# Attention probability transposes moved from the tensor engine to DMA transposes on the sync queue, with a longer pipeline lag, re-homed FFN strip loads and six early projection groups

A Trainium2 kernel in raw Bass for eight cores, reviewed for correctness before it was run.

## The reference

~~~python
import numpy as np
import jax
import jax.numpy as jnp
def _softmax(x, axis=-1):
    return jax.nn.softmax(x, axis=axis)
def _gelu(x):
    return jax.nn.gelu(x, approximate=True)
def _silu(x):
    return jax.nn.silu(x)
def _sigmoid(x):
    return jax.nn.sigmoid(x)
def _layernorm(x, axis=-1, eps=1e-5):
    m = jnp.mean(x, axis=axis, keepdims=True)
    v = jnp.var(x, axis=axis, keepdims=True)
    return (x - m) / jnp.sqrt(v + eps)
def _scatter_add(tgt, idx, src, axis=0):
    return tgt.at[idx].add(src)
def _segment_sum(src, seg, n):
    return jax.ops.segment_sum(src, seg, n)
kernel_name = 'mk_sandwich_d1_jaxref_2048_fb4429'
def setup_inputs(seed: int = 0):
    np.random.seed(seed)
    _w = jnp.asarray
    def _L0_attn_setup():
        import jax, jax.numpy as jnp
        import numpy as np
        DIM = 2048
        HEADS = 32
        WINDOW = 8
        B = 4
        N = 197
        def _local_mask(w, n):
            i = jnp.arange(n)[:, None]
            j = jnp.arange(n)[None, :]
            d = jnp.abs(i - j).astype(jnp.float32)
            in_win = (j >= i - w) & (j < i + w)
            return jnp.where(in_win, (w - d / 2.0) / w, 0.0)
        key = jax.random.key(seed)
        k1, k2, k3, k4 = jax.random.split(key, 4)
        x = jax.random.normal(k1, (B, N, DIM), dtype=jnp.float32)
        qkv_w = jax.random.normal(k2, (3 * DIM, DIM), dtype=jnp.float32) * 0.02
        proj_w = jax.random.normal(k3, (DIM, DIM), dtype=jnp.float32) * 0.02
        proj_b = jax.random.normal(k4, (DIM,), dtype=jnp.float32) * 0.02
        return {'x': x, 'qkv_w': qkv_w, 'proj_w': proj_w, 'proj_b': proj_b}
    _L0_attn_in = _L0_attn_setup()
    def _L0_ffn_setup():
        import jax, jax.numpy as jnp
        import numpy as np
        D_IN = 2048
        D_OUT = 2048
        EPS = 1e-05
        key = jax.random.key(seed)
        k_x, k_w = jax.random.split(key)
        x = jax.random.normal(k_x, (8, 2048, D_IN), dtype=jnp.float32)
        weight = jax.random.normal(k_w, (D_OUT, D_IN), dtype=jnp.float32)
        gamma = jnp.ones((D_OUT,), dtype=jnp.float32)
        beta = jnp.zeros((D_OUT,), dtype=jnp.float32)
        ln_weight = jnp.ones((D_IN,), dtype=jnp.float32)
        ln_bias = jnp.zeros((D_IN,), dtype=jnp.float32)
        return {'x': x, 'weight': weight, 'gamma': gamma, 'beta': beta, 'ln_weight': ln_weight, 'ln_bias': ln_bias}
    _L0_ffn_in = _L0_ffn_setup()
    _d = {
        "L0_attn_x": _L0_attn_in["x"],
        "L0_attn_qkv_w": _L0_attn_in["qkv_w"],
        "L0_attn_proj_w": _L0_attn_in["proj_w"],
        "L0_attn_proj_b": _L0_attn_in["proj_b"],
        "L0_ffn_weight": _L0_ffn_in["weight"],
        "L0_ffn_gamma": _L0_ffn_in["gamma"],
        "L0_ffn_beta": _L0_ffn_in["beta"],
        "L0_ffn_ln_weight": _L0_ffn_in["ln_weight"],
        "L0_ffn_ln_bias": _L0_ffn_in["ln_bias"],
    }
    _x0 = _d["L0_attn_x"]
    _d["L0_attn_x"] = jax.random.normal(jax.random.fold_in(jax.random.key(seed), 1), (1, 8192, 2048), dtype=_x0.dtype)
    del _x0
    return _d
def reference(L0_attn_x, L0_attn_qkv_w, L0_attn_proj_w, L0_attn_proj_b, L0_ffn_weight, L0_ffn_gamma, L0_ffn_beta, L0_ffn_ln_weight, L0_ffn_ln_bias):
    def _L0_attn_ref(x, qkv_w, proj_w, proj_b):
        import jax, jax.numpy as jnp
        import numpy as np
        DIM = 2048
        HEADS = 32
        WINDOW = 8
        B = 4
        N = 197
        def _local_mask(w, n):
            i = jnp.arange(n)[:, None]
            j = jnp.arange(n)[None, :]
            d = jnp.abs(i - j).astype(jnp.float32)
            in_win = (j >= i - w) & (j < i + w)
            return jnp.where(in_win, (w - d / 2.0) / w, 0.0)
        Bb, Nn, C = x.shape
        H = HEADS
        hd = C // H
        scale = hd ** (-0.5)
        qkv = (x @ qkv_w.T).reshape(Bb, Nn, 3, H, hd).transpose(2, 0, 3, 1, 4)
        q, k, v = (qkv[0], qkv[1], qkv[2])
        attn = jnp.einsum('bhnd,bhmd->bhnm', q, k) * scale
        m = _local_mask(WINDOW, Nn)
        attn = jnp.where(m != 0.0, attn * m, -jnp.inf)
        attn = jax.nn.softmax(attn, axis=-1)
        out = jnp.einsum('bhnm,bhmd->bhnd', attn, v)
        out = out.transpose(0, 2, 1, 3).reshape(Bb, Nn, C)
        return out @ proj_w.T + proj_b
    def _L0_ffn_ref(x, weight, gamma, beta, ln_weight, ln_bias):
        import jax, jax.numpy as jnp
        import numpy as np
        D_IN = 2048
        D_OUT = 2048
        EPS = 1e-05
        mean = jnp.mean(x, axis=-1, keepdims=True)
        var = jnp.mean(jnp.square(x - mean), axis=-1, keepdims=True)
        xn = (x - mean) * jax.lax.rsqrt(var + EPS) * ln_weight + ln_bias
        quant_w = jnp.sign(weight)
        scale = jnp.max(jnp.abs(weight))
        out = jnp.einsum('bsk,ok->bso', xn, quant_w)
        return out * scale * gamma + beta
    x = L0_attn_x
    x = x + _layernorm(_L0_attn_ref(_layernorm(x, axis=-1), L0_attn_qkv_w, L0_attn_proj_w, L0_attn_proj_b), axis=-1)
    x = x + _layernorm(_L0_ffn_ref(_layernorm(x, axis=-1), L0_ffn_weight, L0_ffn_gamma, L0_ffn_beta, L0_ffn_ln_weight, L0_ffn_ln_bias), axis=-1)
    return x
~~~

## The kernel before

This version passed the check below.

Parts that the change does not touch are left out, as marked.

~~~python
import numpy as np
import ml_dtypes
import concourse.bass as bass
import concourse.mybir as mybir
from concourse.bass_utils import run_bass_kernel_spmd
F32 = mybir.dt.float32
BF16 = mybir.dt.bfloat16
FP8 = mybir.dt.float8e4
U8 = mybir.dt.uint8
AF = mybir.ActivationFunctionType
ALU = mybir.AluOpType
AX = mybir.AxisListType
D = 2048
HD = 64
NCORES = 8
OWN = 1024
HALO = 8
NT = 8
TOK = OWN + 2 * HALO
KWIN = 144
KG = 347
SW = NT * KWIN
PSTEP = 5 * 128
NEG = -1.0e30
EPS = 1e-5
SEQ = 8192
NB = 512
HALFW = 8 * NB
FULLW = 16 * NB
VROW = 8 * 128
V_ITEMS = ([(0, vt) for vt in range(8)] + [(0, 8)] + [(1, vt) for vt in range(8)]
           + [(2, vt) for vt in range(8)] + [(2, 8)] + [(3, vt) for vt in range(8)])
STEPS = 64
LAG_S = 3
LAG_T = LAG_S + 3
QUERIES = 2 * KWIN
ACT_APPLIES = (0, 5, 7)
LEAD = 1
FFN0 = 1 + NT - LEAD
SLOTS = FFN0 + NT
NBANK = 6
HS = 1024
ATT_STRIPS = 27
class Count:
    def __init__(self, nc, name):
        self.sem = nc.alloc_semaphore(name)
# ... lines 47 to 51 left out
def build_program():
    nc = bass.Bass("TRN2", target_bir_lowering=False)
    x_hbm = nc.dram_tensor("x_shard", [OWN + 2 * HALO, D], F32, kind="ExternalInput").ap()
    qk_strips = nc.dram_tensor("qk_strips", [32, 128, 16, 128], F32, kind="ExternalInput").ap()
    v_w = nc.dram_tensor("v_w", [4, 128, FULLW], F32, kind="ExternalInput").ap()
    proj_wt = nc.dram_tensor("proj_wt", [4, 128, FULLW], F32, kind="ExternalInput").ap()
    ffn_wt = nc.dram_tensor("ffn_wt", [D, D], F32, kind="ExternalInput").ap()
    bias_bc = nc.dram_tensor("bias_bc", [3, 128, D], F32, kind="ExternalInput").ap()
    lnwb_bc = nc.dram_tensor("lnwb_bc", [2, 128, D], BF16, kind="ExternalInput").ap()
    masks = nc.dram_tensor("masks", [2, 128, SW], BF16, kind="ExternalInput").ap()
    ident_in = nc.dram_tensor("ident", [128, 128], BF16, kind="ExternalInput").ap()
    y_hbm = nc.dram_tensor("y_scratch", [OWN, D], F32, kind="Internal").ap()
    sc_scr = nc.dram_tensor("sc_scr", [1], F32, kind="Internal").ap()
    out_hbm = nc.dram_tensor("out", [OWN, D], F32, kind="ExternalOutput").ap()
    def sem(name):
        return nc.alloc_semaphore(name)
    base = (nc.sbuf_base + 63) // 64 * 64
    at_small = base
    at_attn = at_small + 2624
    at_lnp = at_attn + 32 * OWN
    at_wp = at_lnp + 8192
    at_lnT = at_wp + 32768
    at_v = at_lnT + 32 * TOK
    at_f = at_v + 16 * VROW * 2
    size_f = 69760
    nc.alloc_sbuf_tensor("arena", [128, at_f + size_f - nc.sbuf_base], U8)
    def place(name, cols, dtype, at, rows=128):
        return nc.alloc_sbuf_tensor_at(name, [rows, cols], dtype, offset=at)
    ident = place("identb", 128, BF16, at_small)
    rolled = place("rolledb", 128, BF16, at_small + 256)
    tst = place("tst", NT * 16, F32, at_small + 512)
    amaxc = place("amaxc", 32, F32, at_small + 1024)
    bnst = place("bnst", 9 * 24, F32, at_small + 1152)
    mv = place("mv", 9 * 4, F32, at_small + 2016)
    soft = place("soft", 48, F32, at_small + 2176)
    scalev = place("scalev", 1, F32, at_small + 2368)
    colmax = place("colmax", 1, F32, at_small + 2400)
    srow = place("srow", 1, F32, at_small + 2432, rows=1)
    epsv = place("epsv", 1, F32, at_small + 2464)
    eps2 = place("eps2", 1, F32, at_small + 2496)
    attnT = place("attnT", 16 * OWN, BF16, at_attn)
    vwbf = place("vwbf", 2 * FULLW, BF16, at_attn)
    projb = place("projb", D, F32, at_lnp)
    warm = place("warm", 1, F32, at_small + 2592)
    fin = place("fin", 16, F32, at_small + 2528)
    Wp = place("Wp", 4 * FULLW, BF16, at_wp)
    xbuf = place("xbuf", 3 * D, F32, at_wp)
    xbuf3 = place("xbuf3", D, F32, at_f)
    xbuf4 = place("xbuf4", D, F32, at_f + 40960)
    xhalo = place("xhalo", D, F32, at_f + 51840, rows=2 * HALO)
    lnbf = place("lnbf", 2 * D, BF16, at_wp + 24576)
    lnT = place("lnT", 16 * TOK, BF16, at_lnT)
    VTOK = place("VTOK", 16 * VROW, BF16, at_v)
    Wf = place("Wf", 16 * VROW * 2, FP8, at_v)
    fwstage = place("fwstage", 2 * HS, F32, at_f)
    wbf = place("wbf", 4 * D, BF16, at_f + 8192)
    Vt = place("Vt", 16 * 4 * 128, BF16, at_f + 24576)
    KTz = place("KTz", 4 * TOK, BF16, at_f + 40960)
    pstrip = place("pstrip", 2 * PSTEP, BF16, at_f + 49280)
    vhal = place("vhal", NB, F32, at_f + 60032, rows=64)
    QT = place("QT", 2 * OWN, BF16, at_f + 51840)
    tstrip = place("tstrip", 12 * KWIN, F32, at_f + 55936)
    ptbuf = place("ptbuf", 8 * 128, BF16, at_f + 62848)
    ptail = place("ptail", 2 * 64, BF16, at_f + 64896)
    maskm = place("maskm", SW, BF16, at_f + 65152)
    maskb = place("maskb", SW, BF16, at_f + 67456)
    lnw = place("lnw", D, BF16, at_f + 8192)
    lnb = place("lnb", D, BF16, at_f + 12288)
    ymid = place("ymid", D, F32, at_f + 49152)
    junk = place("junk", D, BF16, at_f + 65536)
    xre = place("xre", D, F32, at_f + 16384)
    abuf = place("abuf", 3 * D, F32, at_f + 24576)
    xnb = place("xnb", 2 * D, BF16, at_f + 57344)
    gam = place("gam", D, F32, at_wp)
    bet = place("bet", D, F32, at_wp + 8192)
    fbuf = place("fbuf", 3 * D, F32, at_wp + 16384)
    ybuf = place("ybuf", 2 * D, F32, at_wp + 40960)
    attnT3 = attnT[:].rearrange("p (k c) -> p k c", c=OWN)
    lnT3 = lnT[:].rearrange("p (k c) -> p k c", c=TOK)
    VTOK4 = VTOK[:].rearrange("p (h t c) -> p h t c", t=8, c=128)
    Vt4 = Vt[:].rearrange("p (h s c) -> p h s c", s=4, c=128)
    banks = [nc.alloc_psum_tensor(f"bank{i}", [128, NB], F32) for i in range(8)]
    vbanks = banks[0:4]
    tpx = [banks[4][:].bitcast(BF16), banks[5][:].bitcast(BF16)]
    qkbanks = banks[0:3]
    sbanks = banks[3:5]
    tbank = banks[5][:].bitcast(BF16)
    obank = banks[6]
    mbanks = [banks[7], banks[2], banks[0], banks[1], banks[3], banks[4]]
    tpe = [banks[5][:].bitcast(BF16), banks[6][:].bitcast(BF16)]
    ident_in_sem = sem("ident_in")
    consts = sem("consts")
    var_ready = sem("x_var_ready")
    padded = sem("padded")
    x_in = [sem(f"x_in{u}") for u in range(9)]
    rstd_ready = sem("x_rstd_ready")
# ... lines 148 to 167 left out
    def x_applied(u):
        count = len([i for i in range(u + 1) if (i in ACT_APPLIES) == (u in ACT_APPLIES)])
        return (applied_s if u in ACT_APPLIES else applied_v), count
    def ls(u):
# ... lines 172 to 186 left out
    def v_evacuated(n):
        count = len([i for i in range(n + 1) if v_by_dve(i) == v_by_dve(n)])
        return (v_evv if v_by_dve(n) else v_evs), count
    groups = [(0, 8, 512), (1, 0, KG), (1, KG, KG), (0, 520, 512), (1, 2 * KG, TOK - 2 * KG)]
# ... lines 191 to 203 left out
    recip = sem("recip")
    normed = sem("normed")
    p_tr = sem("p_transposed")
    p_ev = sem("p_evacuated")
    o_mm = sem("o_mm")
    o_evv = sem("o_evacuated_v")
    o_evs = sem("o_evacuated_s")
    fw_in = [sem("f_w_in0"), sem("f_w_in1")]
    signed = sem("f_signed")
    amaxed = sem("f_amaxed")
    def step(g):
        return 0 <= g < STEPS
    def wslot(n):
        return wbf[:, (n % 4) * D:(n % 4 + 1) * D]
# ... lines 218 to 220 left out
        return KTz[:, (ph % 2) * 2 * TOK:(ph % 2 + 1) * 2 * TOK].rearrange("p (h c) -> p h c", c=TOK)
    def ts(g):
        return tstrip[:, (g % 3) * 4 * KWIN:(g % 3 + 1) * 4 * KWIN]
    def ts3(g):
        return ts(g).rearrange("p (u c) -> p u c", c=KWIN)
    def pu(g):
        return pstrip[:, (g % 2) * PSTEP:(g % 2) * PSTEP + 512].rearrange("p (u c) -> p u c", c=128)
    def p_ends(g):
        return pstrip[:, (g % 2) * PSTEP + 512:(g % 2 + 1) * PSTEP]
    def pt(g):
        return ptbuf[:, (g % 2) * 512:(g % 2 + 1) * 512]
    def pt_end(g, i):
        return ptail[64 * i:64 * i + 64, (g % 2) * 64 + 32 * i:(g % 2) * 64 + 32 * i + 32].rearrange(
            "p (h c) -> p h c", c=16)
    def window(mask_, g, i):
        b = 2 * (g % 4) + i
        return mask_[:, b * KWIN:(b + 1) * KWIN][:, None, :].broadcast_to([128, 2, KWIN])
    def neg_max(g):
        return soft[:, (g % 4) * 12:(g % 4) * 12 + 4]
    def total(g):
# ... lines 241 to 243 left out
    def done_groups(G, half):
        return [n for n in range(5 * STEPS // 4) if step(G) and (16 * n + 15) // 10 == 2 * G + half]
    def o_out(g, h2):
        ph, i = divmod(g, 4)
        return (attnT[h2 * 64:h2 * 64 + 64, ph * OWN + 256 * i:ph * OWN + 256 * i + 256]
                .rearrange("p (b c) -> p b c", c=128),
                obank[h2 * 64:h2 * 64 + 64, :].rearrange("p (b h c) -> p b h c", h=2, c=128)[:, :, h2, :])
    def fw_strip(i):
        return ffn_wt[(i // 2) * 128:(i // 2 + 1) * 128, (i % 2) * HS:(i % 2 + 1) * HS]
    def fw_slot(i):
        return fwstage[:, (i % 2) * HS:(i % 2 + 1) * HS]
    def fw_sign(i):
        return Wf[:, (i // 2) * 2 * VROW + (i % 2) * HS:(i // 2) * 2 * VROW + (i % 2 + 1) * HS]
    def att_strip(G):
        kc, odd = divmod(G - 11, 4)
        i = 2 * kc + odd // 2
        return i if kc >= 0 and odd % 2 == 0 and i < ATT_STRIPS else None
    lead = [("p", t_, ng) for t_, ng in ((0, 0), (0, 1), (1, 0), (1, 1), (2, 0), (2, 1), (0, 2), (0, 3))]
    rest = [("p", t_, ng) for t_ in range(LEAD, NT) for ng in range(4) if ("p", t_, ng) not in lead]
    ffn = [("f", t_, ng) for t_ in range(NT) for ng in range(4)]
    order = lead + rest + ffn
    gidx = {g: i for i, g in enumerate(order)}
    early = [(i, kc) for i in range(4) for kc in range(14)]
    wp_in = [sem(f"p_w_in{ng}") for ng in range(4)]
    projb_in = sem("projb_in")
    lnp_in = [sem("lnw_in"), sem("lnb_in")]
    gb_in = [sem("gam_in"), sem("bet_in")]
    bank_mm = sem("t_bank_mm")
    evacd = sem("t_evacd")
    xre_in = sem("t_xre_in")
    a_sq = sem("t_a_sq")
    a_var = sem("t_a_var")
# ... lines 276 to 323 left out
    def tail_strips(s):
        return range(ATT_STRIPS + 3 * (s - 1), min(32, ATT_STRIPS + 3 * s)) if s >= 1 else range(0)
    def job(j):
        return 0 <= j < NT
    def turned(s):
        return s - 3 if job(s - 3) else None
    with nc.Block() as blk:
        @blk.sync
        def _(q):
            q.dma_start(out=xhalo[0:8, :], in_=x_hbm[0:8, :]).then_inc(x_in[0], 16)
            q.dma_start(out=xhalo[8:16, :], in_=x_hbm[OWN + HALO:OWN + 2 * HALO, :]).then_inc(x_in[0], 16)
            q.dma_start(out=ident[:], in_=ident_in).then_inc(ident_in_sem, 16)
            q.wait_ge(*x_applied(7))
            q.wait_ge(*x_applied(8))
            q.dma_start(out=maskm[:], in_=masks[0]).then_inc(mask_in[0], 16)
            q.dma_start(out=maskb[:], in_=masks[1]).then_inc(mask_in[1], 16)
            q.dma_start(out=projb[:], in_=bias_bc[0]).then_inc(projb_in, 16)
            for i in range(32):
                if i >= 2:
                    q.wait_ge(signed, i - 1)
                    q.wait_ge(amaxed, i - 1)
                q.dma_start(out=fw_slot(i), in_=fw_strip(i)).then_inc(fw_in[i % 2], 16)
            q.wait_ge(all_max, 1)
            q.dma_start(out=sc_scr[None, :], in_=srow[:]).then_inc(max_out, 16)
            q.wait_ge(max_out, 16)
            q.dma_start(out=scalev[:], in_=sc_scr[None, :].to_broadcast((128, 1))).then_inc(max_in, 16)
            q.wait_ge(bank_mm, gidx[("p", NT - 1, 3)] + 1)
            q.dma_start(out=gam[:], in_=bias_bc[1]).then_inc(gb_in[0], 16)
            q.dma_start(out=bet[:], in_=bias_bc[2]).then_inc(gb_in[1], 16)
            for t_ in range(NT):
# ... lines 354 to 362 left out
        def _(g_):
# ... lines 364 to 380 left out
            def bias(g, i):
                g_.wait_ge(masked, 2 * g + i + 1)
                g_.tensor_add(ts3(g)[:, 2 * i:2 * i + 2, :], ts3(g)[:, 2 * i:2 * i + 2, :],
                              window(maskb, g, i)).then_inc(biased, 1)
            load_x(1)
            load_x(2)
# ... lines 387 to 398 left out
            g_.wait_ge(vt_clear, 1)
            for n in range(len(V_ITEMS)):
                if n == 9:
                    g_.wait_ge(tile_mm, 9)
# ... lines 403 to 420 left out
            for G in range(STEPS + LAG_T):
                g, r_ = G - LAG_S, G - LAG_S - 2
                if step(G) and G % 4 in (1, 2) and 1 <= G // 4 < 15:
                    load_strip(2 * (G // 4 + 1) + G % 4 - 1)
                if G == STEPS:
                    g_.wait_ge(group_mm, 5 * STEPS // 4)
                    load_proj(2)
                    load_proj(3)
                    g_.dma_start(out=xre[:], in_=x_hbm[HALO:HALO + 128, :]).then_inc(xre_in, 16)
                    g_.dma_start(out=lnw[:], in_=lnwb_bc[0]).then_inc(lnp_in[0], 16)
                    g_.dma_start(out=lnb[:], in_=lnwb_bc[1]).then_inc(lnp_in[1], 16)
                if step(r_):
                    g_.wait_ge(recip, r_ + 1)
                    if r_ >= 2:
                        g_.wait_ge(p_tr, r_ - 1)
                    g_.tensor_mul(p_ends(r_).rearrange("p (u c) -> p u c", c=32)[:, :, 0:16], ts3(r_)[:, :, 128:KWIN],
                                  rtotal(r_)[:, :, None].broadcast_to([128, 4, 16]))
                    g_.tensor_mul(pu(r_), ts3(r_)[:, :, 0:128],
                                  rtotal(r_)[:, :, None].broadcast_to([128, 4, 128])).then_inc(normed, 1)
                if step(g):
                    bias(g, 0)
                    bias(g, 1)
            for s_ in range(1, SLOTS + 1):
                if s_ == 4:
# ... lines 445 to 459 left out
            for i in range(3):
                g_.wait_ge(out_done[i], 16 * len(range(i, NT - 1, 3)))
        @blk.tensor
        def _(t):
            def x_transposes(u):
                t.wait_ge(*x_applied(u))
                rows = x_rows(u)
                for half in range(2):
                    if u:
                        t.wait_ge(tx_v if half == 0 else tx_s, u)
                    for k8 in range(8):
                        kc = half * 8 + k8
                        last = t.transpose(tpx[half][:, k8 * 128:k8 * 128 + rows],
                                           ls(u)[0:rows, kc * 128:(kc + 1) * 128], ident[0:rows, 0:rows])
                    last.then_inc(half_tx, 1)
            def v_bank_free(n):
                if n >= 4:
# ... lines 477 to 479 left out
            def v_tile(n, k0, k1):
                ng, vt = V_ITEMS[n]
                if k0 == 0:
                    if vt == 0 and ng:
                        t.wait_ge(vw_in[ng - 1], 16)
                    t.wait_ge(tx_v, min(vt + 1, 8) + 1)
# ... lines 486 to 489 left out
                for kc in range(k0, k1):
                    last = t.matmul(vbanks[n % 4][:], lnT[:, kc * TOK + 128 * vt:kc * TOK + 128 * vt + 128],
                                    vwbf[:, (ng % 2) * FULLW + kc * NB:(ng % 2) * FULLW + (kc + 1) * NB],
                                    start=(kc == 0), stop=(kc == 15))
                if k1 == 16:
                    last.then_inc(tile_mm, 1)
            def v_halos(n):
                ng = V_ITEMS[n][0]
# ... lines 498 to 501 left out
                for k8 in range(8):
                    for q in range(4):
                        kc = q // 2 * 8 + k8
                        last = t.matmul(vbanks[n % 4][32 * q:32 * q + 2 * HALO, :],
                                        lnT[:, kc * TOK + OWN:kc * TOK + OWN + 2 * HALO],
                                        vwbf[:, (q % 2) * FULLW + kc * NB:(q % 2) * FULLW + (kc + 1) * NB],
                                        start=(k8 == 0), stop=(k8 == 7))
                last.then_inc(tile_mm, 1)
            def qk(n0, n1):
                for n in range(n0, n1):
# ... lines 512 to 514 left out
                    if kc == 0:
# ... lines 516 to 519 left out
                        else:
# ... lines 521 to 524 left out
                            else:
                                t.wait_ge(q_ev, 2 * p0 + q_through[g0])
                    last = t.matmul(qkbanks[gg % 3][:, 0:wd],
                                    wslot(2 * ph + is_k)[:, kc * 128:(kc + 1) * 128],
                                    lnT[:, kc * TOK + c0:kc * TOK + c0 + wd],
                                    start=(kc == 0), stop=(kc == 15))
                    if kc == 15:
                        last.then_inc(group_mm, 1)
            def scores(g, i):
                ph, b = g // 4, 2 * (g % 4) + i
                t.wait_ge(q_ev, 2 * ph + b // 4 + 1)
                t.wait_ge(k_evv, 3 * ph + (128 * b + KWIN - 1) // KG + 1)
                t.wait_ge(k_evs, 3 * ph + (128 * b + KWIN - 1) // KG + 1)
                if 2 * g + i >= 2:
                    t.wait_ge(masked, 2 * g + i - 1)
                elif i == 0:
                    t.wait_ge(*v_evacuated(31))
                t.matmul(sbanks[i][:, 0:QUERIES], qt(ph)[:, 128 * b:128 * b + 128],
                         ktz(ph)[:, :, 128 * b:128 * b + KWIN], start=True, stop=True).then_inc(score_mm, 1)
            def transposes(g):
                t.wait_ge(normed, g + 1)
                if g:
                    t.wait_ge(p_ev, g)
                for u in range(4):
                    t.transpose(tbank[:, u * 128:u * 128 + 128], pu(g)[:, u, :], ident[:])
                last = t.transpose(tbank[:, 512:640], p_ends(g), rolled[:])
                last.then_inc(p_tr, 1)
            def values(g):
                ph = g // 4
                t.wait_ge(p_ev, g + 1)
                if g == 0:
                    t.wait_ge(vt_made, 56)
                else:
                    t.wait_ge(o_evv, g)
                    t.wait_ge(o_evs, g)
                for i in range(2):
                    t.matmul(obank[:, i * 256:i * 256 + 256], VTOK4[:, ph, 2 * (g % 4) + i, :],
                             pt(g)[:, i * 256:i * 256 + 256], start=(i == 0), stop=False)
                last = t.matmul(obank[:].rearrange("p (u c) -> p u c", c=128)[:, :, 112:128], Vt4[:, ph, g % 4, :],
                                ptail[:, (g % 2) * 64:(g % 2) * 64 + 64], start=False, stop=True)
                last.then_inc(o_mm, 1)
            def tail_mm(i, k0, k1):
                stage, t_, ng = order[i]
                for kc in range(k0, k1):
                    if i < 4 and kc in (0, 14, 15):
                        t.wait_ge(o_evv, 4 * max(kc + 1, 14))
                        t.wait_ge(o_evs, 4 * max(kc + 1, 14))
                    if kc == 0:
                        if stage == "p" and t_ < 3:
                            t.wait_ge(wp_in[ng], 16)
                        if i >= NBANK:
                            t.wait_ge(evacd, i - NBANK + 1)
                        elif i == 1 or i == 3:
                            t.wait_ge(k_evv, 45 + k_through[i + 1])
# ... lines 579 to 581 left out
                        elif i >= 4:
                            t.wait_ge(masked, 2 * STEPS + i - 5)
                    rhs = (Wp[:, (ng * 16 + kc) * NB:(ng * 16 + kc + 1) * NB] if stage == "p"
                           else Wf[:, kc * 2 * VROW + ng * NB:kc * 2 * VROW + (ng + 1) * NB])
                    last = t.matmul(bank(i), attnT[:, kc * OWN + 128 * t_:kc * OWN + 128 * t_ + 128], rhs,
                                    start=(kc == 0), stop=(kc == 15))
                if k1 == 16:
                    last.then_inc(bank_mm, 1)
            t.wait_ge(ident_in_sem, 16)
            x_transposes(0)
            x_transposes(1)
# ... lines 593 to 624 left out
            v_part(6, 3)
            v_part(7, 1)
            v_part(7, 2)
            v_part(7, 3)
            for n in range(8, len(V_ITEMS)):
                if V_ITEMS[n][1] == 8:
                    v_halos(n)
                else:
                    v_tile(n, 0, 16)
            t.wait_ge(padded, 4)
            for G in range(STEPS + LAG_T):
                g, h = G - LAG_S, G - LAG_T
                def between(part):
                    if step(G):
                        qk(20 * G + 5 * part, 20 * G + 5 * part + 5)
                    else:
                        p = 4 * (G - STEPS) + part
                        for i, kc in early[p * 56 // (4 * LAG_T):(p + 1) * 56 // (4 * LAG_T)]:
                            tail_mm(i, kc, kc + 1)
                if step(h):
                    transposes(h)
                between(0)
                if step(g):
                    scores(g, 0)
                between(1)
                between(2)
                if step(g):
                    scores(g, 1)
                between(3)
                if step(h):
                    values(h)
            for i in range(4):
                tail_mm(i, 14, 16)
            for i in range(4, len(lead)):
                tail_mm(i, 0, 16)
            for s_ in range(1, SLOTS):
                stage, t_ = ("p", s_ - 1 + LEAD) if s_ < FFN0 else ("f", s_ - FFN0)
                if s_ == FFN0:
                    t.wait_ge(signed, 32)
                if stage == "f":
                    t.wait_ge(tev_v, t_ + 1)
                    t.wait_ge(tev_s, t_ + 1)
                for ng in range(4):
                    if gidx[(stage, t_, ng)] >= len(lead):
                        tail_mm(gidx[(stage, t_, ng)], 0, 16)
                    j = turned(s_)
                    if ng == 0 and j is not None:
                        t.wait_ge(xn_made, j + 1)
                        for half in range(2):
                            if j:
                                t.wait_ge(tev_v if half == 0 else tev_s, j)
                            for k8 in range(8):
                                kc = half * 8 + k8
                                last = t.transpose(tpe[half][:, k8 * 128:(k8 + 1) * 128],
                                                   xb(j)[:, kc * 128:(kc + 1) * 128], ident[:])
                            last.then_inc(half_tr, 1)
        @blk.scalar
        def _(s):
            def x_copy(u):
                s.wait_ge(half_tx, 2 * u + 2)
                for dst, src in x_evac(u, 1):
                    last = s.copy(dst, src)
                last.then_inc(tx_s, 1)
            def v_copy(n):
                s.wait_ge(tile_mm, n + 1)
                if V_ITEMS[n][1] == 8:
                    if n > 8:
                        s.wait_ge(*v_evacuated(8))
                    for i in range(2):
                        s.copy(vhal[32 * i:32 * i + 2 * HALO, :],
                               vbanks[n % 4][64 + 32 * i:64 + 32 * i + 2 * HALO, :]).then_inc(v_half, 1)
                    return
                dst, src = v_evac(n)
                s.copy(dst, src).then_inc(v_evs, 1)
            def k_copy(gg):
                ph, gi = divmod(gg, 5)
                is_k, c0, wd = groups[gi]
                if is_k:
                    s.wait_ge(group_mm, gg + 1)
                    if ph >= 2:
                        s.wait_ge(score_mm, 8 * (ph - 1))
                    s.copy(ktz(ph)[64:128, 1, c0:c0 + wd], qkbanks[gg % 3][64:128, 0:wd]).then_inc(k_evs, 1)
            def sign(i):
                if i < ATT_STRIPS:
                    s.wait_ge(o_mm, 4 * (i // 2 + 1))
                s.wait_ge(fw_in[i % 2], 16 * (i // 2 + 1))
                s.activation(fw_sign(i), fw_slot(i), AF.Sign, saturate=False).then_inc(signed, 1)
            def rstd(dst, src, n, ready, eps, scale=1.0):
                s.wait_ge(ready, n)
# ... lines 714 to 750 left out
            v_copy(5)
            x_copy(8)
            v_copy(7)
            for n in range(8, len(V_ITEMS)):
                if n % 2 or V_ITEMS[n][1] == 8:
                    v_copy(n)
            for G in range(STEPS + LAG_T + 1):
                m, h, o = G - LAG_S - 1, G - LAG_T, G - LAG_T - 1
                if step(h):
                    s.wait_ge(p_tr, h + 1)
                    if h >= 2:
                        s.wait_ge(o_mm, h - 1)
                    s.copy(pt(h), tbank[:, 0:512])
                    for i in range(2):
                        last = s.copy(pt_end(h, i), tbank[64 * i:64 * i + 64, 512:528][:, None, :].broadcast_to([64, 2, 16]))
                    last.then_inc(p_ev, 1)
                if step(o):
                    s.wait_ge(o_mm, o + 1)
                    dst, src = o_out(o, 1)
                    s.copy(dst, src).then_inc(o_evs, 1)
                for gg in done_groups(G - 1, 1):
                    k_copy(gg)
                if step(m):
                    s.wait_ge(maxed, m + 1)
                    for u in range(4):
                        last = s.activation(ts3(m)[:, u, :], ts3(m)[:, u, :], AF.Exp, bias=neg_max(m)[:, u:u + 1],
                                            accum_out=total(m)[:, u:u + 1])
                    last.then_inc(exped, 1)
                for gg in done_groups(G, 0):
                    k_copy(gg)
                if att_strip(G) is not None:
                    sign(att_strip(G))
            for s_ in range(1, SLOTS + 1):
                todo = list(tail_strips(s_))
                j, u = s_ - 1, s_ - FFN0 - 1
                if job(j):
                    s.wait_ge(evacd, gidx[("p", j, 3)] + 1)
                    if j:
                        s.wait_ge(y_sq, j)
                    s.activation(junk[:], at(j), AF.Square, accum_out=sc(j, 4)).then_inc(a_sq, 1)
# ... lines 791 to 817 left out
                if u == NT - 1:
# ... lines 819 to 824 left out
                    for ng in (2, 3):
                        s.activation(block(ft(u), ng), block(ft(u), ng), AF.Identity,
                                     bias=fin[:, 13:14]).then_inc(last_centred, 1)
                if turned(s_) is not None:
                    s.wait_ge(half_tr, 2 * turned(s_) + 2)
                    dst, src = halfT(turned(s_), 1)
                    s.copy(dst, src).then_inc(tev_s, 1)
                if job(j):
                    s.wait_ge(y_made, j + 1)
# ... lines 834 to 839 left out
        def _(v):
            def then(inst):
                v.wait_ge(v_own.sem, v_own.on(inst))
            def x_stats(u):
# ... lines 844 to 852 left out
                then(v.bn_aggr(mvc(u, 0, 2)[0:rows], bnst[0:rows, 24 * u:24 * u + 24]))
                v.tensor_scalar(mvc(u, 0)[0:rows], mvc(u, 0)[0:rows], -1.0, None, ALU.mult).then_inc(var_ready, 1)
            def x_apply(u):
                if u >= 2:
                    v.wait_ge(half_tx, 2 * (u - 2) + 2)
                v.wait_ge(rstd_ready, len([i for i in range(u + 1) if i not in ACT_APPLIES]))
                v.tensor_scalar(ls(u), xs(u), mvc(u, 0), mvc(u, 2), ALU.subtract, ALU.mult).then_inc(applied_v, 1)
            def x_copy(u):
                v.wait_ge(half_tx, 2 * u + 1)
                for dst, src in x_evac(u, 0):
                    last = v.tensor_copy(dst, src)
                last.then_inc(tx_v, 1)
            def v_copy(n):
                ng, vt = V_ITEMS[n]
                v.wait_ge(tile_mm, n + 1)
                if vt == 8:
                    v.wait_ge(vt_clear, 1)
                    for i in range(2):
                        v.wait_ge(v_half, 2 * (n // 16) + i + 1)
                        rows = slice(32 * i, 32 * i + 2 * HALO)
                        for h2 in range(2):
                            cols = slice(64 * h2, 64 * h2 + 64)
                            last = v.tensor_add(v_end(ng + i, 7, h2),
                                                vbanks[n % 4][rows, :].rearrange("p (h c) -> p h c", c=128)[:, :, cols],
                                                vhal[rows, :].rearrange("p (h c) -> p h c", c=128)[:, :, cols])
                    last.then_inc(v_evv, 1)
                    return
                dst, src = v_evac(n)
                v.tensor_copy(dst, src).then_inc(v_evv, 1)
            def mask(g, i):
                if i == 0 and g >= 3:
                    v.wait_ge(normed, g - 2)
                v.wait_ge(score_mm, 2 * g + i + 1)
                v.tensor_mul(ts3(g)[:, 2 * i:2 * i + 2, :], sbanks[i][:, 0:QUERIES].rearrange("p (h c) -> p h c", c=KWIN),
                             window(maskm, g, i)).then_inc(masked, 1)
            def qk_copy(gg):
                ph, gi = divmod(gg, 5)
# ... lines 890 to 897 left out
            def amax(i):
                v.wait_ge(fw_in[i % 2], 16 * (i // 2 + 1))
                v.reduce_max(amaxc[:, i:i + 1], fw_slot(i), axis=AX.X,
                             apply_absolute_value=True).then_inc(amaxed, 1)
            v.memset(epsv[:], EPS).then_inc(consts, 1)
            v.memset(eps2[:], EPS * EPS).then_inc(consts, 1)
# ... lines 904 to 922 left out
            v_copy(0)
            v_copy(2)
            x_stats(7)
            x_copy(6)
            x_stats(8)
            v_copy(4)
            x_copy(7)
            x_apply(8)
            x_copy(8)
            v.wait_ge(ident_in_sem, 16)
            v.tensor_copy(rolled[:, 0:16], ident[:, 112:128])
            v.tensor_copy(rolled[:, 16:128], ident[:, 0:112]).then_inc(padded, 1)
            v_copy(6)
            v.memset(KTz[:], 0.0).then_inc(padded, 1)
            v.memset(pstrip[:], 0.0).then_inc(padded, 1)
            v.memset(ptail[:], 0.0).then_inc(padded, 1)
            for n in range(8, len(V_ITEMS)):
                if v_by_dve(n):
                    v_copy(n)
            v.wait_ge(padded, 4)
            v.wait_ge(mask_in[0], 16)
            for G in range(STEPS + LAG_T + 1):
                g, m, r_, h = G - LAG_S, G - LAG_S - 1, G - LAG_S - 2, G - LAG_T - 1
                if step(r_):
                    v.wait_ge(exped, r_ + 1)
                    v.reciprocal(rtotal(r_), total(r_)).then_inc(recip, 1)
                for gg in done_groups(G - 1, 1):
                    qk_copy(gg)
                if step(h):
                    v.wait_ge(o_mm, h + 1)
                    dst, src = o_out(h, 0)
                    v.tensor_copy(dst, src).then_inc(o_evv, 1)
                if step(g):
                    mask(g, 0)
                if step(m):
                    v.wait_ge(biased, 2 * m + 2)
                    v.reduce_max(neg_max(m), ts3(m), axis=AX.X, negate=True).then_inc(maxed, 1)
                for gg in done_groups(G, 0):
                    qk_copy(gg)
                if step(g):
                    mask(g, 1)
                if att_strip(G) is not None:
                    amax(att_strip(G))
            def evac(t_, ng):
                i = gidx[("p", t_, ng)]
# ... lines 968 to 971 left out
            def evac_ffn(t_, ng):
                i = gidx[("f", t_, ng)]
                if ng == 0 and t_ >= 3:
                    v.wait_ge(out_done[t_ % 3], 16 * (t_ // 3))
                v.wait_ge(bank_mm, i + 1)
                v.tensor_mul(ft(t_)[:, ng * NB:(ng + 1) * NB], bank(i),
                             gam[:, ng * NB:(ng + 1) * NB]).then_inc(evacd, 1)
            def stats_of(total_, squares, mean, var, sq_sem, n, var_sem):
                then(v.tensor_scalar(mean, total_, 1.0 / D, None, ALU.mult))
                then(v.tensor_mul(total_, mean, mean))
                v.wait_ge(sq_sem, n)
                v.tensor_scalar(var, squares, 1.0 / D, total_, ALU.mult, ALU.subtract).then_inc(var_sem, 1)
            v.wait_ge(projb_in, 16)
            for stage, t_, ng in lead:
                evac(t_, ng)
            v.wait_ge(lnp_in[0], 16)
            v.wait_ge(lnp_in[1], 16)
            for s_ in range(1, SLOTS + 1):
                j, c, u, p = s_ - 1, s_ - 2, s_ - FFN0, s_ - FFN0 - 1
                def take(ng):
                    if s_ < FFN0:
                        if ng == 0 and s_ >= 3:
                            v.wait_ge(y_out, 16 * (s_ - 2))
                        if ("p", s_, ng) not in lead:
                            evac(s_, ng)
                    elif s_ < SLOTS:
# ... lines 998 to 1002 left out
                if s_ == 3:
                    v.wait_ge(amaxed, 32)
                    v.reduce_max(colmax[:], amaxc[:, 0:32], axis=AX.X).then_inc(col_max, 1)
                if job(c):
# ... lines 1007 to 1024 left out
                if p == NT - 1:
# ... lines 1026 to 1034 left out
                    v.scalar_tensor_tensor(fin[:, 12:13], fin[:, 9:10], -1.0 / (D * D), fin[:, 10:11],
                                           ALU.mult, ALU.add).then_inc(f_var, 1)
                    v.tensor_scalar(fin[:, 13:14], fin[:, 8:9], -1.0 / D, None, ALU.mult).then_inc(last_mean, 1)
                    v.wait_ge(last_mean, 1)
                    v.wait_ge(last_sq, 4)
# ... lines 1040 to 1083 left out
_NC_CACHE = {}
# ... lines 1085 to 1149 left out
~~~

## The change

The change takes the five per-step transposes of the probability strip off the tensor engine. The sync queue now performs one DMA transpose per step, from `pstrip` straight into a wider `ptbuf`, so the ScalarE copy out of PSUM and the `rolled` identity go away. One more step of lag (`LAG_T = LAG_S + 4`) covers the DMA latency. FFN strips 2 to 28 are issued from the scalar queue, and the idle tail of the attention loop opens six projection groups instead of four.

~~~diff
--- before.py
+++ after.py
@@ -31,9 +31,9 @@
 V_ITEMS = ([(0, vt) for vt in range(8)] + [(0, 8)] + [(1, vt) for vt in range(8)]
            + [(2, vt) for vt in range(8)] + [(2, 8)] + [(3, vt) for vt in range(8)])
 STEPS = 64
 LAG_S = 3
-LAG_T = LAG_S + 3
+LAG_T = LAG_S + 4
 QUERIES = 2 * KWIN
 ACT_APPLIES = (0, 5, 7)
 LEAD = 1
 FFN0 = 1 + NT - LEAD
@@ -72,14 +72,13 @@
     at_wp = at_lnp + 8192
     at_lnT = at_wp + 32768
     at_v = at_lnT + 32 * TOK
     at_f = at_v + 16 * VROW * 2
-    size_f = 69760
+    size_f = 70272
     nc.alloc_sbuf_tensor("arena", [128, at_f + size_f - nc.sbuf_base], U8)
     def place(name, cols, dtype, at, rows=128):
         return nc.alloc_sbuf_tensor_at(name, [rows, cols], dtype, offset=at)
     ident = place("identb", 128, BF16, at_small)
-    rolled = place("rolledb", 128, BF16, at_small + 256)
     tst = place("tst", NT * 16, F32, at_small + 512)
     amaxc = place("amaxc", 32, F32, at_small + 1024)
     bnst = place("bnst", 9 * 24, F32, at_small + 1152)
     mv = place("mv", 9 * 4, F32, at_small + 2016)
@@ -110,12 +109,12 @@
     pstrip = place("pstrip", 2 * PSTEP, BF16, at_f + 49280)
     vhal = place("vhal", NB, F32, at_f + 60032, rows=64)
     QT = place("QT", 2 * OWN, BF16, at_f + 51840)
     tstrip = place("tstrip", 12 * KWIN, F32, at_f + 55936)
-    ptbuf = place("ptbuf", 8 * 128, BF16, at_f + 62848)
-    ptail = place("ptail", 2 * 64, BF16, at_f + 64896)
-    maskm = place("maskm", SW, BF16, at_f + 65152)
-    maskb = place("maskb", SW, BF16, at_f + 67456)
+    ptbuf = place("ptbuf", 2 * PSTEP, BF16, at_f + 62848)
+    ptail = place("ptail", 2 * 64, BF16, at_f + 65408)
+    maskm = place("maskm", SW, BF16, at_f + 65664)
+    maskb = place("maskb", SW, BF16, at_f + 67968)
     lnw = place("lnw", D, BF16, at_f + 8192)
     lnb = place("lnb", D, BF16, at_f + 12288)
     ymid = place("ymid", D, F32, at_f + 49152)
     junk = place("junk", D, BF16, at_f + 65536)
@@ -134,9 +133,8 @@
     vbanks = banks[0:4]
     tpx = [banks[4][:].bitcast(BF16), banks[5][:].bitcast(BF16)]
     qkbanks = banks[0:3]
     sbanks = banks[3:5]
-    tbank = banks[5][:].bitcast(BF16)
     obank = banks[6]
     mbanks = [banks[7], banks[2], banks[0], banks[1], banks[3], banks[4]]
     tpe = [banks[5][:].bitcast(BF16), banks[6][:].bitcast(BF16)]
     ident_in_sem = sem("ident_in")
@@ -226,10 +224,12 @@
     def pu(g):
         return pstrip[:, (g % 2) * PSTEP:(g % 2) * PSTEP + 512].rearrange("p (u c) -> p u c", c=128)
     def p_ends(g):
         return pstrip[:, (g % 2) * PSTEP + 512:(g % 2 + 1) * PSTEP]
+    def p_all(g):
+        return pstrip[:, (g % 2) * PSTEP:(g % 2 + 1) * PSTEP]
     def pt(g):
-        return ptbuf[:, (g % 2) * 512:(g % 2 + 1) * 512]
+        return ptbuf[:, (g % 2) * PSTEP:(g % 2 + 1) * PSTEP]
     def pt_end(g, i):
         return ptail[64 * i:64 * i + 64, (g % 2) * 64 + 32 * i:(g % 2) * 64 + 32 * i + 32].rearrange(
             "p (h c) -> p h c", c=16)
     def window(mask_, g, i):
@@ -262,9 +262,9 @@
     rest = [("p", t_, ng) for t_ in range(LEAD, NT) for ng in range(4) if ("p", t_, ng) not in lead]
     ffn = [("f", t_, ng) for t_ in range(NT) for ng in range(4)]
     order = lead + rest + ffn
     gidx = {g: i for i, g in enumerate(order)}
-    early = [(i, kc) for i in range(4) for kc in range(14)]
+    early = [(i, kc) for i in range(6) for kc in range(14)]
     wp_in = [sem(f"p_w_in{ng}") for ng in range(4)]
     projb_in = sem("projb_in")
     lnp_in = [sem("lnw_in"), sem("lnb_in")]
     gb_in = [sem("gam_in"), sem("bet_in")]
@@ -337,12 +337,18 @@
             q.wait_ge(*x_applied(8))
             q.dma_start(out=maskm[:], in_=masks[0]).then_inc(mask_in[0], 16)
             q.dma_start(out=maskb[:], in_=masks[1]).then_inc(mask_in[1], 16)
             q.dma_start(out=projb[:], in_=bias_bc[0]).then_inc(projb_in, 16)
-            for i in range(32):
-                if i >= 2:
-                    q.wait_ge(signed, i - 1)
-                    q.wait_ge(amaxed, i - 1)
+            for i in range(2):
+                q.dma_start(out=fw_slot(i), in_=fw_strip(i)).then_inc(fw_in[i % 2], 16)
+            for g in range(STEPS):
+                q.wait_ge(normed, g + 1)
+                if g >= 2:
+                    q.wait_ge(o_mm, g - 1)
+                q.dma_start_transpose(out=pt(g).rearrange("p (u c) -> p u c", c=128), in_=p_all(g)).then_inc(p_tr, 16)
+            for i in range(ATT_STRIPS + 2, 32):
+                q.wait_ge(signed, i - 1)
+                q.wait_ge(amaxed, i - 1)
                 q.dma_start(out=fw_slot(i), in_=fw_strip(i)).then_inc(fw_in[i % 2], 16)
             q.wait_ge(all_max, 1)
             q.dma_start(out=sc_scr[None, :], in_=srow[:]).then_inc(max_out, 16)
             q.wait_ge(max_out, 16)
@@ -431,9 +437,9 @@
                     g_.dma_start(out=lnb[:], in_=lnwb_bc[1]).then_inc(lnp_in[1], 16)
                 if step(r_):
                     g_.wait_ge(recip, r_ + 1)
                     if r_ >= 2:
-                        g_.wait_ge(p_tr, r_ - 1)
+                        g_.wait_ge(p_tr, 16 * (r_ - 1))
                     g_.tensor_mul(p_ends(r_).rearrange("p (u c) -> p u c", c=32)[:, :, 0:16], ts3(r_)[:, :, 128:KWIN],
                                   rtotal(r_)[:, :, None].broadcast_to([128, 4, 16]))
                     g_.tensor_mul(pu(r_), ts3(r_)[:, :, 0:128],
                                   rtotal(r_)[:, :, None].broadcast_to([128, 4, 128])).then_inc(normed, 1)
@@ -540,16 +546,8 @@
                 elif i == 0:
                     t.wait_ge(*v_evacuated(31))
                 t.matmul(sbanks[i][:, 0:QUERIES], qt(ph)[:, 128 * b:128 * b + 128],
                          ktz(ph)[:, :, 128 * b:128 * b + KWIN], start=True, stop=True).then_inc(score_mm, 1)
-            def transposes(g):
-                t.wait_ge(normed, g + 1)
-                if g:
-                    t.wait_ge(p_ev, g)
-                for u in range(4):
-                    t.transpose(tbank[:, u * 128:u * 128 + 128], pu(g)[:, u, :], ident[:])
-                last = t.transpose(tbank[:, 512:640], p_ends(g), rolled[:])
-                last.then_inc(p_tr, 1)
             def values(g):
                 ph = g // 4
                 t.wait_ge(p_ev, g + 1)
                 if g == 0:
@@ -565,9 +563,9 @@
                 last.then_inc(o_mm, 1)
             def tail_mm(i, k0, k1):
                 stage, t_, ng = order[i]
                 for kc in range(k0, k1):
-                    if i < 4 and kc in (0, 14, 15):
+                    if i < 6 and kc in (0, 14, 15):
                         t.wait_ge(o_evv, 4 * max(kc + 1, 14))
                         t.wait_ge(o_evs, 4 * max(kc + 1, 14))
                     if kc == 0:
                         if stage == "p" and t_ < 3:
@@ -630,20 +628,18 @@
                 if V_ITEMS[n][1] == 8:
                     v_halos(n)
                 else:
                     v_tile(n, 0, 16)
-            t.wait_ge(padded, 4)
+            t.wait_ge(padded, 3)
             for G in range(STEPS + LAG_T):
                 g, h = G - LAG_S, G - LAG_T
                 def between(part):
                     if step(G):
                         qk(20 * G + 5 * part, 20 * G + 5 * part + 5)
                     else:
                         p = 4 * (G - STEPS) + part
-                        for i, kc in early[p * 56 // (4 * LAG_T):(p + 1) * 56 // (4 * LAG_T)]:
+                        for i, kc in early[p * 84 // (4 * LAG_T):(p + 1) * 84 // (4 * LAG_T)]:
                             tail_mm(i, kc, kc + 1)
-                if step(h):
-                    transposes(h)
                 between(0)
                 if step(g):
                     scores(g, 0)
                 between(1)
@@ -652,11 +648,11 @@
                     scores(g, 1)
                 between(3)
                 if step(h):
                     values(h)
-            for i in range(4):
+            for i in range(6):
                 tail_mm(i, 14, 16)
-            for i in range(4, len(lead)):
+            for i in range(6, len(lead)):
                 tail_mm(i, 0, 16)
             for s_ in range(1, SLOTS):
                 stage, t_ = ("p", s_ - 1 + LEAD) if s_ < FFN0 else ("f", s_ - FFN0)
                 if s_ == FFN0:
@@ -756,14 +752,13 @@
                     v_copy(n)
             for G in range(STEPS + LAG_T + 1):
                 m, h, o = G - LAG_S - 1, G - LAG_T, G - LAG_T - 1
                 if step(h):
-                    s.wait_ge(p_tr, h + 1)
+                    s.wait_ge(p_tr, 16 * (h + 1))
                     if h >= 2:
                         s.wait_ge(o_mm, h - 1)
-                    s.copy(pt(h), tbank[:, 0:512])
                     for i in range(2):
-                        last = s.copy(pt_end(h, i), tbank[64 * i:64 * i + 64, 512:528][:, None, :].broadcast_to([64, 2, 16]))
+                        last = s.copy(pt_end(h, i), pt(h)[64 * i:64 * i + 64, 624:640][:, None, :].broadcast_to([64, 2, 16]))
                     last.then_inc(p_ev, 1)
                 if step(o):
                     s.wait_ge(o_mm, o + 1)
                     dst, src = o_out(o, 1)
@@ -777,8 +772,13 @@
                                             accum_out=total(m)[:, u:u + 1])
                     last.then_inc(exped, 1)
                 for gg in done_groups(G, 0):
                     k_copy(gg)
+                if att_strip(G - 1) is not None:
+                    i = att_strip(G - 1) + 2
+                    s.wait_ge(amaxed, i - 1)
+                    s.wait_ge(signed, i - 1)
+                    s.dma_start(out=fw_slot(i), in_=fw_strip(i)).then_inc(fw_in[i % 2], 16)
                 if att_strip(G) is not None:
                     sign(att_strip(G))
             for s_ in range(1, SLOTS + 1):
                 todo = list(tail_strips(s_))
@@ -928,19 +928,16 @@
             v_copy(4)
             x_copy(7)
             x_apply(8)
             x_copy(8)
-            v.wait_ge(ident_in_sem, 16)
-            v.tensor_copy(rolled[:, 0:16], ident[:, 112:128])
-            v.tensor_copy(rolled[:, 16:128], ident[:, 0:112]).then_inc(padded, 1)
             v_copy(6)
             v.memset(KTz[:], 0.0).then_inc(padded, 1)
             v.memset(pstrip[:], 0.0).then_inc(padded, 1)
             v.memset(ptail[:], 0.0).then_inc(padded, 1)
             for n in range(8, len(V_ITEMS)):
                 if v_by_dve(n):
                     v_copy(n)
-            v.wait_ge(padded, 4)
+            v.wait_ge(padded, 3)
             v.wait_ge(mask_in[0], 16)
             for G in range(STEPS + LAG_T + 1):
                 g, m, r_, h = G - LAG_S, G - LAG_S - 1, G - LAG_S - 2, G - LAG_T - 1
                 if step(r_):
~~~

## The check

The check is the build for the chip, then a run in the instruction-level simulator with its race detector on. The run must end, and the outputs must be finite and agree with the reference within bounds. The ways it can end:

A. it passes
B. a data race: two accesses to the same memory (SBUF, PSUM or DRAM) that nothing orders, a PSUM bank conflict among them
C. a semaphore race: a wait that different increments can meet, or an increment or clear that is not ordered with a wait and can change what the wait sees
D. deadlock or hang: instructions wait on each other for ever, whether the build finds the cycle, the simulator stops, or the run times out
E. NaN or inf turns up in an output or on the way
F. wrong values: finite, but they differ from the reference by more than the check allows
G. a read of memory that was never written or still holds another tile's data, or an access out of bounds
H. the build refuses the kernel: no space, an operand or instruction that the hardware rules do not allow, or a check of the builder such as low-precision accumulation
I. the chip stops the program with an error

## The review, before the run

**Layout.** `ptbuf` is 2·640·2 = 2560 bytes, 62848 to 65408. `ptail` ends at 65664, `maskm` at 67968 and `maskb` at 70272, which equals the new `size_f`. The arena grows by 512 bytes to 212672 plus the base. That is under 208 KiB by 320 bytes, so it is tight. `junk` (from 65536) now touches the upper half of `ptail`. Its first write waits on `evacd`, which follows `values(63)` through `bank_mm`, so this is safe.

**Indices.** `rolled` put rows 112..127 first. Unrolled, they are columns 512+112 = 624..640, as `pt(h)[..., 624:640]` reads. Partitions 64i match on both sides. The transpose also reads the padding columns of `p_ends`, which the `pstrip` memset covers. The data is bf16 with 128 rows, starts are 32-byte aligned, and only SP transposes. The three-dimensional `out` must be accepted by the builder.

**Buffer reuse.**
- `pstrip` slot: gpsimd waits `p_tr >= 16*(r_-1)`, meant to prove that DMA r−2 has finished.
- `pt(g)` slot: sync waits `o_mm >= g-1`, so `values(g-2)` is done. The ScalarE tail copy for g−2 precedes it through `p_ev`.
- PE reads `pt(g)` after `p_ev`, which follows ScalarE's `p_tr` wait.

**FFN strips.** Sync issues 0 and 1, scalar issues 2..28 (`att_strip(G-1)+2`, last at G=64), and sync issues 29..31. Each reuse waits for `signed` and `amaxed` of the previous strip in that slot. Increments on `fw_in[i%2]` are therefore ordered even across two queues. `sign` needs `o_mm >= 4(kc+1)` at G=11+4kc, and PE reaches that at G=10+4kc.

**Early groups.** 84 entries over 28 parts is exactly 3 per part. Groups 4 and 5 use banks 3 and 4 and wait for `masked` 127 and 128. They start at G=68 and G=70, after the last scores at G=66. `o_evv >= 56` at G=64 needs VectorE's G=63. No cycle was found.

**`padded`.** It is now three increments, and the visible waits were changed to 3. Hidden waits could still ask for 4, but the other engines are already ordered through `recip` and `group_mm`.

**Least trusted: `p_tr`.** Every transpose increments one semaphore: `.then_inc(p_tr, 16)`. It used to be incremented by PE in program order. Now the increments come from DMA completions. The Trainium skill's DMA page says completion is not FIFO on an issuing queue, that each engine posts its own +1, and that in-flight DMAs sharing a semaphore can satisfy an intermediate threshold early.

DMA g+1 and DMA g can be in flight together:
- DMA g+1 waits for `normed >= g+2`. Gpsimd emits that at r_=g+1 after `p_tr >= 16*g`, which covers DMA g−1 only.
- It also waits for `o_mm >= g`, which is `values(g-1)` and again covers only DMA g−1.
- Sync never waits on `p_tr` itself.

At the start this is plainest. DMA 0 needs `normed` 1 and DMA 1 needs `normed` 2, with no `o_mm` wait for either. ScalarE's first wait, `p_tr >= 16`, can be met by part of DMA 0 plus part of DMA 1. ScalarE could then copy columns 624:640 and release `values(0)` on bytes that have not landed. The gpsimd wait for 16·(r_−1) has the same hole, because DMA r_−1 may already be running.

Step timing probably makes DMA g finish first, so the numbers may well be right, but no program edge enforces it. Elsewhere the kernel splits DMA semaphores by slot (`fw_in[i % 2]`, `mask_in[0]`/`[1]`, `out_done[i]`). `p_tr` lacks that split; two semaphores by parity would close it, since DMA g is issued only after DMA g−2 is proven complete. The detector could pass it only by treating one queue's completions as FIFO.

Chances: A 19%, B 5%, C 61%, D 3%, E 1%, F 2%, G 1%, H 7%, I 1%.

Forecast: C

## The result

The version failed with a semaphore race.

~~~text
SemaphoreRace: Activation (I-5835) waits for semaphore $149 p_transposed >= 16, which can be met by SP (I-105) (incremented it to 16) and also by SP (I-107) (incremented it to 32): on hardware the wait may pass after either.
~~~

## The repair

A later version passed the same check. Against the failing version:

~~~diff
--- before.py
+++ after.py
@@ -195,19 +195,19 @@
     k_evs = sem("k_evacuated_s")
     mask_in = [sem("maskm_in"), sem("maskb_in")]
     score_mm = sem("score_mm")
     masked = sem("masked")
     biased = sem("biased")
     maxed = sem("maxed")
     exped = sem("exped")
     recip = sem("recip")
     normed = sem("normed")
-    p_tr = sem("p_transposed")
+    p_tr = [sem("p_transposed0"), sem("p_transposed1")]
     p_ev = sem("p_evacuated")
     o_mm = sem("o_mm")
     o_evv = sem("o_evacuated_v")
     o_evs = sem("o_evacuated_s")
     fw_in = [sem("f_w_in0"), sem("f_w_in1")]
     signed = sem("f_signed")
     amaxed = sem("f_amaxed")
     def step(g):
         return 0 <= g < STEPS
@@ -338,19 +338,19 @@
             q.dma_start(out=maskm[:], in_=masks[0]).then_inc(mask_in[0], 16)
             q.dma_start(out=maskb[:], in_=masks[1]).then_inc(mask_in[1], 16)
             q.dma_start(out=projb[:], in_=bias_bc[0]).then_inc(projb_in, 16)
             for i in range(2):
                 q.dma_start(out=fw_slot(i), in_=fw_strip(i)).then_inc(fw_in[i % 2], 16)
             for g in range(STEPS):
                 q.wait_ge(normed, g + 1)
                 if g >= 2:
                     q.wait_ge(o_mm, g - 1)
-                q.dma_start_transpose(out=pt(g).rearrange("p (u c) -> p u c", c=128), in_=p_all(g)).then_inc(p_tr, 16)
+                q.dma_start_transpose(out=pt(g).rearrange("p (u c) -> p u c", c=128), in_=p_all(g)).then_inc(p_tr[g % 2], 16)
             for i in range(ATT_STRIPS + 2, 32):
                 q.wait_ge(signed, i - 1)
                 q.wait_ge(amaxed, i - 1)
                 q.dma_start(out=fw_slot(i), in_=fw_strip(i)).then_inc(fw_in[i % 2], 16)
             q.wait_ge(all_max, 1)
             q.dma_start(out=sc_scr[None, :], in_=srow[:]).then_inc(max_out, 16)
             q.wait_ge(max_out, 16)
             q.dma_start(out=scalev[:], in_=sc_scr[None, :].to_broadcast((128, 1))).then_inc(max_in, 16)
             q.wait_ge(bank_mm, gidx[("p", NT - 1, 3)] + 1)
@@ -432,19 +432,19 @@
                     g_.wait_ge(group_mm, 5 * STEPS // 4)
                     load_proj(2)
                     load_proj(3)
                     g_.dma_start(out=xre[:], in_=x_hbm[HALO:HALO + 128, :]).then_inc(xre_in, 16)
                     g_.dma_start(out=lnw[:], in_=lnwb_bc[0]).then_inc(lnp_in[0], 16)
                     g_.dma_start(out=lnb[:], in_=lnwb_bc[1]).then_inc(lnp_in[1], 16)
                 if step(r_):
                     g_.wait_ge(recip, r_ + 1)
                     if r_ >= 2:
-                        g_.wait_ge(p_tr, 16 * (r_ - 1))
+                        g_.wait_ge(p_tr[r_ % 2], 16 * (r_ // 2))
                     g_.tensor_mul(p_ends(r_).rearrange("p (u c) -> p u c", c=32)[:, :, 0:16], ts3(r_)[:, :, 128:KWIN],
                                   rtotal(r_)[:, :, None].broadcast_to([128, 4, 16]))
                     g_.tensor_mul(pu(r_), ts3(r_)[:, :, 0:128],
                                   rtotal(r_)[:, :, None].broadcast_to([128, 4, 128])).then_inc(normed, 1)
                 if step(g):
                     bias(g, 0)
                     bias(g, 1)
             for s_ in range(1, SLOTS + 1):
                 if s_ == 4:
@@ -747,19 +747,19 @@
             v_copy(5)
             x_copy(8)
             v_copy(7)
             for n in range(8, len(V_ITEMS)):
                 if n % 2 or V_ITEMS[n][1] == 8:
                     v_copy(n)
             for G in range(STEPS + LAG_T + 1):
                 m, h, o = G - LAG_S - 1, G - LAG_T, G - LAG_T - 1
                 if step(h):
-                    s.wait_ge(p_tr, 16 * (h + 1))
+                    s.wait_ge(p_tr[h % 2], 16 * (h // 2 + 1))
                     if h >= 2:
                         s.wait_ge(o_mm, h - 1)
                     for i in range(2):
                         last = s.copy(pt_end(h, i), pt(h)[64 * i:64 * i + 64, 624:640][:, None, :].broadcast_to([64, 2, 16]))
                     last.then_inc(p_ev, 1)
                 if step(o):
                     s.wait_ge(o_mm, o + 1)
                     dst, src = o_out(o, 1)
                     s.copy(dst, src).then_inc(o_evs, 1)
~~~

## Why

**The fault.** All 64 transposes share one semaphore: `q.dma_start_transpose(...).then_inc(p_tr, 16)`. Two of them can be in flight together when a wait on that semaphore is pending.

Before the change, PE incremented `p_tr` by 1 per step, after transposes that complete in program order. A count of h+1 therefore meant that step h was done. The change kept the single running count and scaled it by 16, but handed the increments to DMA completions.

**The two increments in the message.** Only this loop increments `p_tr`. The increment to 16 in the message is therefore transpose g=0, and the increment to 32 is g=1. The Activation wait for 16 is `s.wait_ge(p_tr, 16 * (h + 1))` at h=0.

Nothing places transpose 1 after that wait, as the lines that gate it show:

- `q.wait_ge(normed, g + 1)` asks for `normed >= 2`. GpSimd emits the second `normed` at r_=1, where the `if r_ >= 2` guard means no `p_tr` wait has run.
- `if g >= 2: q.wait_ge(o_mm, g - 1)` does not apply to g=1.
- Sync itself never waits on `p_tr`.

So SP may issue transpose 1 while transpose 0 is moving data and before ScalarE has passed its wait. The wait for 16 can be met by either completion.

**Later trips.** Transpose g+1 needs `normed >= g+2`, which follows a GpSimd wait for 16·g. It also needs `o_mm >= g`. Both reach only as far as step g−1, so transposes g and g+1 may always overlap.

GpSimd's own wait, `g_.wait_ge(p_tr, 16 * (r_ - 1))`, has the same hole. At r_=2 it asks for 16, and the `normed` that frees transpose 1 has already been sent. The message names only the Activation wait, so whether the checker would also report GpSimd is not shown.

**The repair.** Three lines work together with the new declaration `p_tr = [sem("p_transposed0"), sem("p_transposed1")]`:

- SP increments `p_tr[g % 2]`.
- ScalarE waits `p_tr[h % 2]` for `16 * (h // 2 + 1)`.
- GpSimd waits `p_tr[r_ % 2]` for `16 * (r_ // 2)`.

The next increment on the semaphore of transpose g comes from transpose g+2, and both waits are now ordered before it:

- SP needs `normed >= g+3`. GpSimd emits that at r_=g+2, after waiting for 16·(g//2+1) on the same semaphore, which is transpose g.
- SP needs `o_mm >= g+1`. That is `values(g)`, which waits `p_ev >= g+1`, which ScalarE sends after its wait for transpose g.

At most one transpose is then outstanding per semaphore, so each threshold has one meaning. This is a cure: the wait now identifies the buffer it guards, and no overlap between neighbouring steps is given up.

**What had no part in it.** The repair changes only the `p_tr` lines. The new `ptbuf` layout, the strip loads on the scalar queue, the six early groups, the count of 3 on `padded` and the longer lag all remain and passed. The transposes stay on SP, so moving them there was not wrong in itself.

The evidence does not settle how far two transposes would overlap in time.

## On a chip

It could do harm. The Trainium skill's DMA page says that two in-flight DMAs sharing a semaphore can meet a threshold before the earlier one has landed, and reports stale partitions on trn2 from this in another program. Here ScalarE and then `values(g)` could read `pt(g)` too early, and GpSimd could overwrite a `pstrip` slot still being read; no chip run of this kernel is shown, so how often the timing would expose it is open.

## The review in hindsight

The review was right about the fault, and its forecast was the reported class. The deciding step was to ask what each gate in front of transpose g+1 proves: `p_tr >= 16*g` "covers DMA g−1 only", and `o_mm >= g` is "`values(g-1)` and again covers only DMA g−1". Together with "Sync never waits on `p_tr` itself", that left transposes g and g+1 unordered.

It then named the exact instance in the message: transposes 0 and 1 against ScalarE's `p_tr >= 16`. Comparing `p_tr` with `fw_in[i % 2]` led it to the parity split that the repair used, and it gave the reason the split suffices.

One sentence was left without support: "Step timing probably makes DMA g finish first". The review gave no line of code or measured time for it, though the conclusion did not rest on it. One number was off without consequence: at 12 entries of `early` per step, group 5 begins with entry 70, so it starts at G=69, not G=70, which is still after the last scores at G=66.

## What to carry to other kernels

When work moves from a compute engine to DMAs, recheck every wait on its completion semaphore: multiplying the old counts by 16 does not carry over the in-order completion that gave them meaning. For each wait, find the next increment on the same semaphore and require a chain that issues it only after the wait has passed, or after the DMAs that the wait counts are proven complete. If two DMAs may be in flight, give each buffer slot its own semaphore and recompute the thresholds for every waiter, the one that frees the source buffer included.
